# A change to a kernel

A Trainium2 kernel in Tile. Each change is traced through the code before it is run; then its result is given, and at the end why.

## The inputs

From the reference program:

~~~python
kernel_name = 'mk_seq_postln_d1_jaxref_r4_43dfb8'
~~~

The reference program's inputs, by name, type and shape:

~~~text
L0_attn_x: float32 [8, 1024, 256]
L0_attn_Wq: float32 [256, 1024]
L0_attn_bq: float32 [1024]
L0_attn_Wk: float32 [256, 1024]
L0_attn_bk: float32 [1024]
L0_attn_Wv: float32 [256, 1024]
L0_attn_bv: float32 [1024]
L0_attn_Wo: float32 [1024, 256]
L0_attn_bo: float32 [256]
L0_ffn_in_proj_w: float32 [768, 256]
L0_ffn_in_proj_b: float32 [768]
L0_ffn_out_proj_w: float32 [256, 256]
L0_ffn_out_proj_b: float32 [256]
L0_ffn_ln1_g: float32 [256]
L0_ffn_ln1_b: float32 [256]
L0_ffn_ln2_g: float32 [256]
L0_ffn_ln2_b: float32 [256]
L0_ffn_wg: float32 [256, 8]
L0_ffn_w1: float32 [8, 256, 1024]
L0_ffn_b1: float32 [8, 1024]
L0_ffn_w2: float32 [8, 1024, 256]
L0_ffn_b2: float32 [8, 256]
~~~

## The kernel

This version passes the check below. Parts that the changes do not touch are left out, as marked.

~~~python
from contextlib import ExitStack
import concourse.bass as bass
import concourse.tile as tile
from concourse import mybir
from concourse.masks import make_identity, make_upper_triangular
from concourse._compat import with_exitstack
FP = mybir.dt.float32
BF = mybir.dt.bfloat16
I32 = mybir.dt.int32
ET = mybir.EngineType
AF = mybir.ActivationFunctionType
ALU = mybir.AluOpType
AX = mybir.AxisListType
PSUM = bass.MemoryType.PSUM
P = 128
D = 256
DC = D // P
H1, C1 = 16, 64
HID = H1 * C1
L, N = 8, 1024
NT = L * N // P
NJ = N // P
# ... lines 23 to 28 stand in the diff
def fused_kernel(ctx: ExitStack, tc: tile.TileContext, a: dict, out: bass.AP):
    nc = tc.nc
    const = ctx.enter_context(tc.tile_pool(name="const", bufs=1))
    small = ctx.enter_context(tc.tile_pool(name="small", bufs=4))
    ident = const.tile([P, P], FP, name="ident")
    make_identity(nc, ident)
    mhalf = const.tile([P, 1], FP, name="mhalf")
# ... lines 36 to 44 stand in the diff
        mv = small.tile([P, 2], FP, name="mv")
        nc.vector.bn_aggr(out=mv, in_=st)
        ve = small.tile([P, 1], FP, name="ve")
        nc.gpsimd.tensor_scalar(ve, mv[:, 1:2], EPS, None, ALU.add)
        rs = small.tile([P, 1], FP, name="rs")
        nc.gpsimd.tensor_tensor(rs, ve, mhalf, ALU.pow)
# ... lines 51 to 61 stand in the diff
    NR = 4
    with (
        tc.tile_pool(name="aw", bufs=1) as wp,
        tc.tile_pool(name="ax", bufs=2) as xp,
        tc.tile_pool(name="ae", bufs=8) as ep,
        tc.tile_pool(name="aone", bufs=1) as op,
        tc.tile_pool(name="apair", bufs=3, space=PSUM) as pq,
        tc.tile_pool(name="aps", bufs=1, space=PSUM) as pps,
        tc.manual_schedule(),
    ):
        xT_d = a["xT"].rearrange("(c p) t -> p c t", p=P)
        x_d = a["x"].rearrange("(t p) d -> p t d", p=P)
        xT_of = {}
        def load(t):
            xT = xp.tile([P, DC, P], FP, name="xT")
            nc.sync.dma_start(xT, xT_d[:, :, t * P : (t + 1) * P])
            xT_of[t] = xT
        load(0)
        w, bias = {}, {}
        for n in ("k", "q", "v"):
            w[n] = wp.tile([P, DC, HID], FP, name=f"w{n}")
            nc.sync.dma_start(w[n], a[f"W{n}"].rearrange("(c p) f -> p c f", p=P))
        for n in ("k", "q"):
            bias[n] = wp.tile([P, HID], FP, name=f"b{n}")
            nc.scalar.dma_start(bias[n], a[f"b{n}"].partition_broadcast(P))
        nc.vector.tensor_scalar(bias["q"], bias["q"], C1**-0.5, None, ALU.mult)
        bv = wp.tile([P, HID // P], FP, name="bv")
        nc.scalar.dma_start(bv, a["bv"].rearrange("(c p) -> p c", p=P), allow_slow_non_contiguous=True)
        wo = wp.tile([P, HID // P, D], FP, name="wo")
        nc.sync.dma_start(wo, a["Wo"].rearrange("(c p) d -> p c d", p=P))
        bo = wp.tile([P, D], FP, name="bo")
        nc.scalar.dma_start(bo, a["bo"].partition_broadcast(P))
        sel = wp.tile([P, 4, 32], BF, name="sel")
        late = wp.tile([P, 32], BF, name="late")
        tri = ep.tile([P, 2, 512], FP, name="e")[:, 0, 0:P]
        nc.gpsimd.memset(tri, -MASKED)
        nc.gpsimd.affine_select(
            out=tri, in_=tri, pattern=[[-1, P]], compare_op=ALU.is_gt, fill=0.0, base=0, channel_multiplier=1
# ... lines 100 to 118 left out
        for i in range(2):
            Ls.append(wp.tile([P, 16, 4, 32], FP, name=f"L{i}"))
# ... lines 121 to 132 left out
        wait = mybir.DependencyInfo(mybir.DependencyClass.Sync, mybir.DependencyReason.DATA)
# ... lines 134 to 140 left out
            ps = pps.tile([P, 512], FP, name="ps")
# ... lines 142 to 148 left out
            ps = pps.tile([P, 512], FP, name="ps")
# ... lines 150 to 165 left out
        def spread_v(t, ww, part):
            src = state["vT", t].rearrange("p i (w u a b) -> p i w u a b", w=2, u=4, a=4)
# ... lines 168 to 179 left out
            ps = pps.tile([P, 512], FP, name="ps")
# ... lines 181 to 220 left out
        def gather(r):
            one = nc.gpsimd.memset(event, 0.0)
            for _, dma in state["moved"]:
                tc.add_manual_dep(one.ins, dma.ins.name, wait, reason="operands")
            state["ready", r % 2] = one, state["moved"]
        def scores(t, c, which):
# ... lines 227 to 229 left out
            pair = [pq.tile([P, 2, 512], FP, name="pair") for _ in range(2)]
# ... lines 231 to 245 left out
            for x, h in enumerate(heads):
                for u in range(4):
# ... lines 248 to 257 left out
                    tc.add_manual_dep(one.ins, ready.ins.name, wait, reason="operands")
                    for part, dma in moved:
                        if part is None or part == u:
                            tc.declare_no_dep(one.ins, dma.ins, reason="waited for by the event")
# ... lines 262 to 267 left out
        def sums(t, c, which):
# ... lines 269 to 272 left out
            for x in range(2):
                h = 2 * which + x
                dst = ps[:, x * 256 : (x + 1) * 256].rearrange("p (b i) -> p b i", b=4)
                for u in range(4):
                    nc.tensor.matmul(
# ... lines 278 to 282 left out
                        skip_group_check=True,
                    )
                for u in range(4):
                    nc.tensor.matmul(
# ... lines 287 to 291 left out
                        skip_group_check=True,
# ... lines 293 to 317 left out
        def turn(t, half):
# ... lines 319 to 321 left out
            ps = pps.tile([P, 512], FP, name="ps")
# ... lines 323 to 355 left out
        after = {4: ("-", turn, 0), 5: ("-", turn, 1)}
# ... lines 357 to 373 left out
        def side(t, job):
# ... lines 375 to 377 left out
            tt = t + {"+": 1, "": 0, "-": -1, "--": -2}[which]
# ... lines 379 to 395 left out
        before = None
        for t in range(NT + 1):
            live, more = t < NT, t + 1 < NT
            for c in range(8):
                if live:
                    scores(t, c, 2)
                if c % 2 == 1 and (live and c < 7 or more):
                    gather((c + 1) // 2 % 4)
                if before is not None:
                    sums(*before, 1)
                    before = None
                if c == 0 and more:
                    load(t + 1)
                if live and c % 2 == 0 and c < 6:
                    build(t, c // 2 + 1)
                elif c == 6 and more:
# ... lines 412 to 417 left out
                    scores(t, c, 0)
                side(t, between.get(c))
                if live:
                    scores(t, c, 1)
                    sums(t, c, 0)
                    before = (t, c)
                for job in fill_b.get(c, ()):
                    side(t, job)
# ... lines 426 to 432 stand in the diff
    NB = P // B
    with (
        tc.tile_pool(name="bw", bufs=1) as wp,
        tc.tile_pool(name="bgroup", bufs=2) as gp,
        tc.tile_pool(name="bx", bufs=3) as xp,
        tc.tile_pool(name="bwork", bufs=2) as kp,
        tc.tile_pool(name="bsc", bufs=2, space=PSUM) as p2,
        tc.tile_pool(name="bps", bufs=1, space=PSUM) as p1,
        tc.tile_pool(name="bfill", bufs=3, space=PSUM) as pf,
        tc.manual_schedule(),
    ):
        wi = wp.tile([P, DC, 3 * D], FP, name="wi")
        nc.scalar.dma_start(wi, a["in_wT"].rearrange("(c p) f -> p c f", p=P))
        bqk = wp.tile([P, 4], FP, name="bqk")
# ... lines 447 to 453 stand in the diff
        nc.sync.dma_start(wout, a["out_wT"].rearrange("(c p) f -> p c f", p=P))
        wg = wp.tile([P, DC, E], FP, name="wg")
# ... lines 456 to 466 stand in the diff
        nc.vector.memset(other, 0.0)
        for h in range(2):
# ... lines 469 to 479 stand in the diff
        def turn_x(j, l0):
            if l0 == 0:
                G["xT", j] = wp.tile([P, DC, NB, L, B], FP, name="xT")
                G["qk", j] = gp.tile([P, DC, 2, N], FP, name="qk")
            ps = pf.tile([P, 512], FP, name="fill")
            for l in range(2):
                for c in range(DC):
                    n = 2 * l + c
                    nc.tensor.transpose(
                        ps[:, n * P : (n + 1) * P], G["x", j][:, l0 + l, c * P : (c + 1) * P], ident
                    )
            for l in range(2):
                nc.vector.tensor_copy(
                    G["xT", j][:, :, :, l0 + l, :],
                    ps[:, l * D : (l + 1) * D].rearrange("p (c b n) -> p c b n", c=DC, n=B),
                )
        def project_qk(j, c, which, half):
            xT = G["xT", j].rearrange("p c b l n -> p c (b l n)")
            cols = slice(half * 512, half * 512 + 512)
            ch = which * DC + c
            ps = pf.tile([P, 512], FP, name="fill")
            for d in range(DC):
                nc.tensor.matmul(
                    ps, wi[:, d, ch * P : (ch + 1) * P], xT[:, d, cols], start=d == 0, stop=d == DC - 1
                )
            nc.scalar.activation(
                G["qk", j][:, c, which, cols],
                ps,
                AF.Identity,
                bias=bqk[:, ch : ch + 1],
                scale=1.0 if which else HW**-0.5,
            )
        def project_v(j, b0):
            xT = G["xT", j].rearrange("p c b l n -> p c b (l n)")
            if b0 == 0:
                G["v", j] = gp.tile([P, NB, D], FP, name="v")
            ps = pf.tile([P, 512], FP, name="fill")
# ... lines 517 to 531 left out
        def scores(j, c, ib):
# ... lines 533 to 535 left out
            for h in range(2):
                nc.tensor.matmul(
# ... lines 538 to 542 left out
                    skip_group_check=True,
                )
            for b in range(4):
                cols = slice((4 * ib + b) * P, (4 * ib + b + 1) * P)
                for h in range(2):
                    nc.tensor.matmul(
# ... lines 549 to 553 left out
                        skip_group_check=True,
# ... lines 555 to 561 left out
        def weights(state, half):
            sc, mx, s, sm = state
            for g in range(4 * half, 4 * half + 4):
                nc.scalar.activation(
# ... lines 566 to 568 left out
                    bias=mx[:, g : g + 1],
                    accum_out=sm[:, g : g + 1],
                )
        def normed(state):
            sc, mx, s, sm = state
            nc.vector.reciprocal(sm, sm)
            nc.vector.tensor_tensor(s, s, sm[:, :, None].to_broadcast([P, 8, P]), ALU.mult)
        def turn_s(state):
            pt, s = state[0], state[2]
# ... lines 578 to 582 left out
        def weighted(j, c, ib, sT):
            if c == 0 and ib == 0:
                G["oT", j] = gp.tile([P, DC, L, P], FP, name="oT")
            ps = pf.tile([P, 512], FP, name="fill")
            for b in range(4):
                for h in range(2):
                    ch = (2 * c + h) * HW
                    nc.tensor.matmul(
                        ps[h * HW : (h + 1) * HW, b * P : (b + 1) * P],
                        G["v", j][:, 4 * ib + b, ch : ch + HW],
# ... lines 593 to 595 left out
                        skip_group_check=True,
                    )
            nc.scalar.copy(
                G["oT", j][:, c, :, 64 * ib : 64 * ib + 64].rearrange("p l (b n) -> p b l n", n=B),
                ps.rearrange("p (b l n) -> p b l n", b=4, n=B),
            )
        def residual(j, l0):
            xb = kp.tile([P, 2, D], FP, name="xb")
            nc.gpsimd.tensor_tensor(
                xb, G["x", j][:, l0 : l0 + 2, :], rows["out_b"][:, None, :].to_broadcast([P, 2, D]), ALU.add
            )
            return xb
        def output(j, l0):
            xb = residual(j, l0)
            ps = pf.tile([P, 512], FP, name="fill")
            for l in range(2):
                for c in range(DC):
                    nc.tensor.matmul(
                        ps[:, l * D : (l + 1) * D],
                        G["oT", j][:, c, l0 + l, :],
                        wout[:, c, :],
                        start=c == 0,
                        stop=c == DC - 1,
                    )
            r = kp.tile([P, 2, D], FP, name="r")
            nc.vector.tensor_tensor(r, ps.rearrange("p (l d) -> p l d", l=2), xb, ALU.add)
# ... lines 622 to 634 stand in the diff
            for l in range(2):
                for c in range(DC):
                    n = 2 * l + c
                    nc.tensor.transpose(
                        ps[:, n * P : (n + 1) * P], y[:, l, c * P : (c + 1) * P], ident
                    )
            yT = kp.tile([P, 4, P], FP, name="yT")
            nc.scalar.copy(yT, ps)
            G["yT", j, l0] = yT
        def logits(j, l0):
            yT = G["yT", j, l0]
            ps = pf.tile([P, 512], FP, name="fill")
            for l in range(2):
                for c in range(DC):
                    nc.tensor.matmul(
                        ps[:, l * E : (l + 1) * E],
                        yT[:, 2 * l + c, :],
                        wg[:, c, :],
# ... lines 653 to 659 stand in the diff
            nc.sync.dma_start(w1, a["w1T"][e, f0 : f0 + 2 * P, :].rearrange("(c p) d -> p c d", p=P))
            w2 = kp.tile([P, 2, D], FP, name="w2")
            nc.sync.dma_start(w2, a["w2"][e, f0 : f0 + 2 * P, :].rearrange("(c p) d -> p c d", p=P))
            G["we", e, piece] = w1, w2
        def expert(e, piece):
            w1, w2 = G["we", e, piece]
            if piece == 0:
                G["pw", e] = p1.tile([P, 512], FP, name="pw")
            pw = G["pw", e]
            for i in range(2):
                fc = piece * 2 + i
                for d in range(DC):
                    nc.tensor.matmul(
                        pw[:, d * D : (d + 1) * D],
                        w1[:, i, d * P : (d + 1) * P],
                        w2[:, i, :],
                        start=fc == 0 and d == 0,
                        stop=fc == FC - 1,
                        skip_group_check=True,
                    )
                nc.vector.scalar_tensor_tensor(
                    acc[:, e, :], w2[:, i, :], b1[:, fc, e : e + 1], acc[:, e, :], ALU.mult, ALU.add
# ... lines 682 to 691 stand in the diff
            N = nxt < NJ
            O = prv >= 0
            X = 0 <= j < NJ
            def put(part, ok, fn, *args):
                if ok:
                    o[part].append((fn, *args))
# ... lines 698 to 708 stand in the diff
            put(0, N, project_qk, nxt, 0, 0, 0)
            put(1, O, normal, prv, 2)
            put(1, O, turn_y, prv, 0)
            put(1, O, output, prv, 4)
            put(1, N, project_qk, nxt, 0, 0, 1)
            put(1, O, logits, prv, 0)
            put(1, O, normal, prv, 4)
            put(1, O, turn_y, prv, 2)
            put(1, X, expert, j, 1)
            put(1, N, project_v, nxt, 0)
            put(1, O, logits, prv, 2)
            put(1, N, project_qk, nxt, 0, 1, 0)
            put(2, O, turn_y, prv, 4)
            put(2, O, output, prv, 6)
            put(2, N, project_qk, nxt, 0, 1, 1)
            put(2, O, logits, prv, 4)
            put(2, O, normal, prv, 6)
            put(2, X, expert, j, 2)
            put(2, N, project_v, nxt, 2)
            put(2, N, project_qk, nxt, 1, 0, 0)
            put(2, N, project_v, nxt, 4)
            put(3, O, turn_y, prv, 6)
# ... lines 731 to 738 stand in the diff
        for j in range(-1, NJ + 1):
            if j < 0:
                load_x(0)
                load_x(1)
            parts = fills(j)
            for n in range(4):
                work = list(parts[n])
                def some(k):
                    for _ in range(k):
                        if work and not (n == 0 and before and work[0][0] is output):
                            fn, *args = work.pop(0)
# ... lines 750 to 760 stand in the diff
                    some(1)
                    weights(st, 0)
                if before:
                    sT = turn_s(before[3])
                    some(2 if live else 0)
                if live:
                    weights(st, 1)
                    normed(st)
                if before:
                    weighted(*before[:3], sT)
                before = None
                some(len(work))
                if live:
# ... lines 774 to 1039 stand in the diff
    from concourse.bass_utils import run_bass_kernel_spmd as run
    v = {n: np.asarray(x) for n, x in inputs.items()}
    at = {n[len("L0_attn_") :]: x for n, x in v.items() if n.startswith("L0_attn_")}
    ff = {n[len("L0_ffn_") :]: x for n, x in v.items() if n.startswith("L0_ffn_")}
    x = at["x"].reshape(L * N, D)
    arrays = {
        "x": x,
        "xT": x.T,
# ... lines 1048 to 1051 left out
        "in_b_v": ff["in_proj_b"][2 * D :],
        "out_wT": ff["out_proj_w"].T,
        "out_b": ff["out_proj_b"],
# ... lines 1055 to 1058 left out
        **{n: ff[n] for n in ("wg", "ln1_g", "ln1_b", "ln2_g", "ln2_b")},
# ... lines 1060 to 1065 left out
    aps = {
        n[len("in_") :]: nc.dram_tensor(n, w.shape, mybir.dt.from_np(w.dtype), kind="ExternalInput").ap()
        for n, w in arrays.items()
    }
    out = nc.dram_tensor("out", (L * N, D), FP, kind="ExternalOutput").ap()
    with tile.TileContext(nc) as tc:
        fused_kernel(tc, aps, out)
    r = run(nc, [arrays], core_ids=[0])
    return r.results[0]["out"].reshape(L, N, D)
~~~

## The check

Each version is built for the chip and then run in the instruction-level simulator with its race detector on. The run must end, and the outputs must be finite and agree with the reference within bounds. A version can fail by a data race, a semaphore race, a deadlock, NaN or inf, wrong values, a read of memory that it has not written, or a refusal by the build. The simulator fills memory that was never written with NaN and refuses most reads of bytes that still belong to an earlier tile. Tile gives a tile its slot at its first write; tiles of one tag take their slots in the order in which the code first writes them, while other ready work may be reordered; a deadlock over slots is found when the kernel is built.

## Change 1, to the kernel above

~~~diff
--- before.py
+++ after.py
@@ -23,6 +23,7 @@
 E, FF = 8, 1024
 FC = FF // P
 CAP = L * N // E
+RW = 2 * D + 1
 EPS = 1e-5
 MASKED = 1e30
 @with_exitstack
@@ -36,9 +37,7 @@
     nc.gpsimd.memset(mhalf, -0.5)
     dram = ctx.enter_context(tc.tile_pool(name="dram", bufs=1, space=bass.MemoryType.DRAM))
     x1_d = dram.tile([L * N, D], FP, name="x1_d")
-    y1_d = dram.tile([L * N, D], FP, name="y1_d")
-    disp_d = dram.tile([2 * E * CAP, D], FP, name="disp_d")
-    moe_d = dram.tile([E * CAP + 1, D], FP, name="moe_d")
+    rows_d = dram.tile([L * N, RW], FP, name="rows_d")
     def norm_scalars(r):
         st = small.tile([P, 6], FP, name="st")
         nc.vector.bn_stats(out=st, in_=r)
@@ -51,11 +50,37 @@
         return mv[:, 0:1], rs
     phase_a(tc, a, ident, x1_d, norm_scalars)
     late = ctx.enter_context(tc.tile_pool(name="late", bufs=1))
-    w12 = late.tile([P, DC, E, D], FP, name="w12")
-    bias = late.tile([P, E, D], FP, name="bias")
-    lg = late.tile([P, NT, E], FP, name="lg")
-    phase_b(tc, a, ident, x1_d, y1_d, disp_d, w12, bias, lg, norm_scalars)
-    phase_c(tc, a, ident, x1_d, y1_d, disp_d, moe_d, w12, bias, lg, norm_scalars, out)
+    keep = {
+        "w12": late.tile([P, DC, E, D], FP, name="w12"),
+        "acc": late.tile([P, E, D], FP, name="acc"),
+        "hot": late.tile([P, E, NT], FP, name="hot"),
+        "gain": late.tile([P, D], FP, name="gain"),
+        "red": late.tile([P, NT], FP, name="red"),
+    }
+    constants(nc, late, keep)
+    nc.scalar.dma_start(keep["gain"], a["ln2_g"].partition_broadcast(P))
+    phase_b(tc, a, ident, x1_d, rows_d, keep, norm_scalars)
+    phase_c(tc, ident, rows_d, keep, out)
+def constants(nc, late, keep):
+    def new(name, shape):
+        keep[name] = late.tile(shape, FP, name=name)
+        return keep[name]
+    def count(name, shape, pattern, base, step):
+        nc.gpsimd.iota(
+            new(name, shape), pattern=pattern, base=base, channel_multiplier=step, allow_small_or_imprecise_dtypes=True
+        )
+    nc.gpsimd.memset(new("ones", [P, P]), 1.0)
+    make_upper_triangular(nc, new("before", [P, P]), val=1.0, diag=False)
+    rank = new("rank", [P, E])
+    for e in range(E):
+        nc.gpsimd.memset(rank[:, e : e + 1], float(E - e))
+    carry = new("carry", [P, E, NT])
+    nc.gpsimd.memset(carry, 1.0)
+    nc.gpsimd.memset(carry[:, :, 0:1], 0.0)
+    count("first", [P, E], [[CAP, E]], 0, 0)
+    count("place", [P, NT], [[P, NT]], 0, 1)
+    count("column", [P, P], [[1, P]], 0, 0)
+    nc.gpsimd.memset(new("quarter", [P, 1]), 0.25 * EPS)
 def phase_a(tc, a, ident, x1_d, norm_scalars):
     nc = tc.nc
     G = 4
@@ -426,7 +451,7 @@
                 side(t, after.get(c))
         normal(NT - 1)
         store(NT - 1)
-def phase_b(tc, a, ident, x1_d, y1_d, disp_d, w12, bias, lg, norm_scalars):
+def phase_b(tc, a, ident, x1_d, rows_d, keep, norm_scalars):
     nc = tc.nc
     HW = 64
     B = P // L
@@ -447,7 +472,7 @@
         nc.scalar.dma_start(bqk, a["in_b_qk"].rearrange("(c p) -> p c", p=P))
         nc.vector.tensor_scalar(bqk[:, 0:2], bqk[:, 0:2], HW**-0.5, None, ALU.mult)
         rows = {}
-        for n in ("in_b_v", "out_b", "ln1_g", "ln1_b"):
+        for n in ("in_b_v", "out_b", "ln1_g", "ln1_b", "ln2_b"):
             rows[n] = wp.tile([P, D], FP, name=f"row_{n}")
             nc.scalar.dma_start(rows[n], a[n].partition_broadcast(P))
         wout = wp.tile([P, DC, D], FP, name="wout")
@@ -456,11 +481,9 @@
         nc.sync.dma_start(wg, a["wg"].rearrange("(c p) e -> p c e", p=P))
         b1 = wp.tile([P, FC, E], FP, name="b1")
         nc.sync.dma_start(b1, a["b1T"].rearrange("(c p) e -> p c e", p=P))
-        acc = wp.tile([P, E, D], FP, name="acc")
+        w12, acc = keep["w12"], keep["acc"]
         nc.gpsimd.memset(acc, 0.0)
         nc.sync.dma_start(acc[0:1].rearrange("p e d -> p (e d)"), a["b2"].rearrange("(o e) d -> o (e d)", o=1))
-        ones = wp.tile([P, P], FP, name="ones")
-        nc.gpsimd.memset(ones, 1.0)
         rep = wp.tile([P, L, B], BF, name="rep")
         other = wp.tile([P, L, B], BF, name="other")
         nc.vector.memset(rep, 0.0)
@@ -469,11 +492,11 @@
             r = slice(h * HW, h * HW + B)
             nc.vector.tensor_copy(rep[r], ident[r, None, r].to_broadcast([B, L, B]))
             nc.vector.tensor_scalar(other[r], rep[r], -1.0, MASKED, ALU.add, ALU.mult)
-        zeros = wp.tile([P, 1024], FP, name="zeros")
-        nc.gpsimd.memset(zeros, 0.0)
         G = {}
         x1_v = x1_d.rearrange("(l j p) d -> j p l d", p=P, j=NJ)
-        y1_v = y1_d.rearrange("(l j p) d -> j p l d", p=P, j=NJ)
+        rows_v = rows_d.rearrange("(l j p) d -> j p l d", p=P, j=NJ)
+        hot_v = keep["hot"].rearrange("p e (l j) -> p j l e", j=NJ)
+        red_v = keep["red"].rearrange("p (l j) -> p j l", j=NJ)
         def load_x(j):
             G["x", j] = xp.tile([P, L, D], FP, name="x")
             nc.sync.dma_start(G["x", j], x1_v[j])
@@ -622,13 +645,18 @@
             G["r", j, l0] = r, [norm_scalars(r[:, l, :]) for l in range(2)]
         def normal(j, l0):
             r, sc = G["r", j, l0]
-            y = kp.tile([P, 2, D], FP, name="y")
+            yx = kp.tile([P, 2, 2 * D], FP, name="yx")
+            y = yx[:, :, :D]
             G["y", j, l0] = y
             for l in range(2):
                 nc.vector.tensor_scalar(y[:, l, :], r[:, l, :], sc[l][0], sc[l][1], ALU.subtract, ALU.mult)
+            both = [P, 2, D]
             for n, op in (("ln1_g", ALU.mult), ("ln1_b", ALU.add)):
-                nc.gpsimd.tensor_tensor(y, y, rows[n][:, None, :].to_broadcast([P, 2, D]), op)
-            nc.sync.dma_start(y1_v[j][:, l0 : l0 + 2, :], y)
+                nc.gpsimd.tensor_tensor(y, y, rows[n][:, None, :].to_broadcast(both), op)
+            nc.gpsimd.tensor_tensor(
+                yx[:, :, D:], G["x", j][:, l0 : l0 + 2, :], rows["ln2_b"][:, None, :].to_broadcast(both), ALU.add
+            )
+            nc.sync.dma_start(rows_v[j][:, l0 : l0 + 2, : 2 * D], yx)
         def turn_y(j, l0):
             y = G["y", j, l0]
             ps = pf.tile([P, 512], FP, name="fill")
@@ -653,7 +681,33 @@
                         start=c == 0,
                         stop=c == DC - 1,
                     )
-            nc.vector.tensor_copy(lg.rearrange("p (l j) e -> p l j e", j=NJ)[:, l0 : l0 + 2, j, :], ps[:, : 2 * E].rearrange("p (l e) -> p l e", l=2))
+            if l0 == 0:
+                G["lg", j] = kp.tile([P, L, E], FP, name="lg")
+            nc.vector.tensor_copy(
+                G["lg", j][:, l0 : l0 + 2, :], ps[:, : 2 * E].rearrange("p (l e) -> p l e", l=2)
+            )
+        def over_experts(v):
+            return v[:, :, None].to_broadcast([P, L, E])
+        def exps(j):
+            lg = G["lg", j]
+            top = kp.tile([P, L], FP, name="top")
+            nc.vector.tensor_reduce(top, lg, AX.X, ALU.max)
+            nc.vector.tensor_tensor(lg, lg, over_experts(top), ALU.subtract)
+            nc.scalar.activation(lg, lg, AF.Exp)
+        def choice(j):
+            lg = G["lg", j]
+            total = kp.tile([P, L], FP, name="total")
+            nc.vector.tensor_reduce(total, lg, AX.X, ALU.add)
+            nc.vector.reciprocal(total, total)
+            nc.vector.tensor_tensor(lg, lg, over_experts(total), ALU.mult)
+            gate = kp.tile([P, L, 1], FP, name="gate")
+            nc.vector.tensor_reduce(gate[:, :, 0], lg, AX.X, ALU.max)
+            nc.sync.dma_start(rows_v[j][:, :, 2 * D :], gate, allow_slow_non_contiguous=True)
+            rank = keep["rank"][:, None, :].to_broadcast([P, L, E])
+            nc.vector.tensor_tensor(lg, lg, over_experts(gate[:, :, 0]), ALU.is_equal)
+            nc.vector.tensor_tensor(lg, lg, rank, ALU.mult)
+            nc.vector.tensor_reduce(red_v[:, j], lg, AX.X, ALU.max)
+            nc.vector.tensor_tensor(hot_v[:, j], rank, over_experts(red_v[:, j]), ALU.is_equal)
         def load_expert(e, piece):
             f0 = piece * 2 * P
             w1 = kp.tile([P, 2, D], FP, name="w1")
@@ -682,10 +736,6 @@
                 )
             if piece == 3:
                 nc.scalar.copy(w12[:, :, e, :], pw.rearrange("p (c d) -> p c d", c=DC))
-        def expert_bias(e):
-            ps = pf.tile([P, 512], FP, name="fill")
-            nc.tensor.matmul(ps[:, :D], ones, acc[:, e, :], start=True, stop=True)
-            nc.scalar.copy(bias[:, e, :], ps[:, :D])
         def fills(j):
             o = [[], [], [], []]
             nxt, prv = j + 1, j - 1
@@ -698,11 +748,9 @@
             put(0, N, turn_x, nxt, 0)
             put(0, N, turn_x, nxt, 2)
             put(0, N, turn_x, nxt, 4)
-            put(0, not N and O, expert_bias, prv)
             put(0, not N and X, expert, j, 0)
             put(0, O, output, prv, 0)
             put(0, N, turn_x, nxt, 6)
-            put(0, N and O, expert_bias, prv)
             put(0, O, output, prv, 2)
             put(0, N and X, expert, j, 0)
             put(0, O, normal, prv, 0)
@@ -731,8 +779,10 @@
             put(3, N, project_qk, nxt, 1, 0, 1)
             put(3, N, project_v, nxt, 6)
             put(3, O, logits, prv, 6)
+            put(3, O, exps, prv)
             put(3, X, expert, j, 3)
             put(3, N, project_qk, nxt, 1, 1, 0)
+            put(3, O, choice, prv)
             put(3, N, project_qk, nxt, 1, 1, 1)
             return o
         before = None
@@ -750,11 +800,6 @@
                             fn(*args)
                 live = 0 <= j < NJ
                 if live:
-                    if n < 2:
-                        z = (2 * j + n) * 512
-                        nc.sync.dma_start(
-                            disp_d[z : z + 512, :].rearrange("(p r) d -> p (r d)", p=P), zeros
-                        )
                     load_expert(j, n)
                     c, ib = divmod(n, 2)
                     st = scores(j, c, ib)
@@ -774,266 +819,270 @@
                     before = j, c, ib, st
                 if n == 2 and 0 <= j and j + 2 < NJ:
                     load_x(j + 2)
-def phase_c(tc, a, ident, x1_d, y1_d, disp_d, moe_d, w12, bias, lg, norm_scalars, out):
+def phase_c(tc, ident, rows_d, keep, out):
     nc = tc.nc
     ST = CAP // P
-    SH = 4
+    Q = 4
+    NQ = NT // Q
     with (
         tc.tile_pool(name="cone", bufs=1) as op,
         tc.tile_pool(name="cwork", bufs=4) as kp,
-        ExitStack() as stage,
-        tc.manual_schedule(engines={ET.PE, ET.Activation, ET.DVE, ET.SP}),
+        tc.tile_pool(name="crow", bufs=5) as gp,
+        tc.tile_pool(name="cnorm", bufs=3) as np_,
+        tc.tile_pool(name="cp", bufs=3, space=PSUM) as pp,
+        tc.tile_pool(name="cq", bufs=4, space=PSUM) as pq,
+        tc.manual_schedule(),
     ):
-        pp = stage.enter_context(tc.tile_pool(name="cp", bufs=3, space=PSUM))
-        p2 = stage.enter_context(tc.tile_pool(name="cps", bufs=3, space=PSUM))
-        ya = op.tile([P, NT, D], FP, name="ya")
-        xa = op.tile([P, NT, D], FP, name="xa")
-        for h in range(8):
-            ts = slice(8 * h, 8 * h + 8)
-            nc.sync.dma_start(ya[:, ts, :], y1_d.rearrange("(t p) d -> p t d", p=P)[:, ts, :])
-        rows = {}
-        for n in ("ln2_g", "ln2_b"):
-            rows[n] = op.tile([P, D], FP, name=f"row_{n}")
-            nc.scalar.dma_start(rows[n], a[n].partition_broadcast(P))
-        ones = op.tile([P, P], FP, name="ones")
-        nc.gpsimd.memset(ones, 1.0)
-        before = op.tile([P, P], FP, name="before")
-        make_upper_triangular(nc, before, val=1.0, diag=False)
-        rank = op.tile([P, E], FP, name="rank")
-        for e in range(E):
-            nc.gpsimd.memset(rank[:, e : e + 1], float(E - e))
-        carry = op.tile([P, E, NT], FP, name="carry")
-        nc.gpsimd.memset(carry, 1.0)
-        nc.gpsimd.memset(carry[:, :, 0:1], 0.0)
-        spare = op.tile([P, NT], FP, name="spare")
-        nc.gpsimd.iota(
-            spare, pattern=[[P, NT]], base=E * CAP, channel_multiplier=1, allow_small_or_imprecise_dtypes=True
+        hot, red, first, place = keep["hot"], keep["red"], keep["first"], keep["place"]
+        flat = hot.rearrange("p e t -> p (e t)")
+        def new(name, shape=(P, NT)):
+            return op.tile(list(shape), FP, name=name)
+        def tt(o, x, y, alu):
+            nc.vector.tensor_tensor(o, x, y, alu)
+        p_in = pp.tile([P, 512], FP, name="ps")
+        nc.tensor.matmul(p_in, keep["before"], flat, start=True, stop=True)
+        p_tot = pp.tile([P, 512], FP, name="ps")
+        nc.tensor.matmul(p_tot, keep["ones"], flat, start=True, stop=True)
+        slot = new("slot")
+        nc.vector.tensor_scalar(slot, red, -float(CAP), float(E * CAP), ALU.mult, ALU.add)
+        carry = keep["carry"].rearrange("p e t -> p (e t)")
+        upto = new("upto", (P, E, NT))
+        nc.vector.tensor_tensor_scan(upto.rearrange("p e t -> p (e t)"), carry, p_tot, 0.0, ALU.mult, ALU.add)
+        run = new("run", (P, E * NT))
+        tt(run, upto.rearrange("p e t -> p (e t)"), p_tot, ALU.subtract)
+        tt(run, run, p_in, ALU.add)
+        tt(run, run, flat, ALU.mult)
+        loc = new("loc")
+        nc.vector.tensor_reduce(loc, run.rearrange("p (e t) -> p t e", e=E), AX.X, ALU.add)
+        over = new("over")
+        nc.vector.tensor_scalar(over, loc, float(CAP), None, ALU.is_ge)
+        p_over = pp.tile([P, 512], FP, name="ps")
+        nc.tensor.matmul(p_over[:, :NT], keep["before"], over, start=True, stop=True)
+        nc.tensor.matmul(p_over[:, NT : 2 * NT], keep["ones"], over, start=True, stop=True)
+        tt(slot, slot, loc, ALU.add)
+        count = new("count", (P, E))
+        nc.vector.tensor_copy(count, upto[:, :, NT - 1])
+        free = new("free", (P, E))
+        nc.vector.tensor_scalar(free, count, -1.0, float(CAP), ALU.mult, ALU.add)
+        nc.vector.tensor_scalar(free, free, 0.0, None, ALU.max)
+        skip = new("skip", (P, E))
+        nc.vector.tensor_tensor_scan(skip, keep["ones"][:, :E], free, 0.0, ALU.mult, ALU.add)
+        tt(skip, skip, free, ALU.subtract)
+        shift = new("shift", (P, 1 + E))
+        nc.vector.memset(shift[:, 0:1], 0.0)
+        tt(shift[:, 1:], count, first, ALU.add)
+        tt(shift[:, 1:], shift[:, 1:], skip, ALU.subtract)
+        jump = new("jump", (P, E))
+        tt(jump, shift[:, 1:], shift[:, :E], ALU.subtract)
+        other = new("other")
+        nc.vector.tensor_tensor_scan(
+            other, keep["ones"][:, :NT], p_over[:, NT : 2 * NT], 0.0, ALU.mult, ALU.add
         )
-        zero = op.tile([1, D], FP, name="zero")
-        nc.gpsimd.memset(zero, 0.0)
-        nc.sync.dma_start(moe_d[E * CAP : E * CAP + 1, :], zero)
+        tt(other, other, p_over[:, NT : 2 * NT], ALU.subtract)
+        tt(other, other, p_over[:, :NT], ALU.add)
+        steps = run.rearrange("p (t e) -> p t e", e=E)
         ALL = [P, NT, E]
-        def over_experts(v):
-            return v[:, :, None].to_broadcast(ALL)
-        red = op.tile([P, NT], FP, name="red")
-        nc.vector.tensor_reduce(red, lg, AX.X, ALU.max)
-        nc.vector.tensor_tensor(lg, lg, over_experts(red), ALU.subtract)
-        nc.scalar.activation(lg, lg, AF.Exp)
-        nc.vector.tensor_reduce(red, lg, AX.X, ALU.add)
-        nc.vector.reciprocal(red, red)
-        nc.vector.tensor_tensor(lg, lg, over_experts(red), ALU.mult)
-        gate = op.tile([P, NT], FP, name="gate")
-        nc.vector.tensor_reduce(gate, lg, AX.X, ALU.max)
-        rank_all = rank[:, None, :].to_broadcast(ALL)
-        nc.vector.tensor_tensor(lg, lg, over_experts(gate), ALU.is_equal)
-        nc.vector.tensor_tensor(lg, lg, rank_all, ALU.mult)
-        nc.vector.tensor_reduce(red, lg, AX.X, ALU.max)
-        hot = op.tile([P, E, NT], FP, name="hot")
-        hot_t = hot.rearrange("p e t -> p t e")
-        nc.vector.tensor_tensor(hot_t, rank_all, over_experts(red), ALU.is_equal)
-        flat = hot.rearrange("p e t -> p (e t)")
-        p_in = pp.tile([P, 512], FP, name="ps")
-        nc.tensor.matmul(p_in, before, flat, start=True, stop=True)
-        p_tot = pp.tile([P, 512], FP, name="ps")
-        nc.tensor.matmul(p_tot, ones, flat, start=True, stop=True)
-        run = op.tile([P, E * NT], FP, name="run")
-        nc.vector.tensor_tensor_scan(
-            run, carry.rearrange("p e t -> p (e t)"), p_tot, 0.0, ALU.mult, ALU.add
+        tt(steps, other[:, :, None].to_broadcast(ALL), skip[:, None, :].to_broadcast(ALL), ALU.is_ge)
+        tt(steps, steps, jump[:, None, :].to_broadcast(ALL), ALU.mult)
+        total = new("total")
+        nc.vector.tensor_reduce(total, steps, AX.X, ALU.add)
+        tt(other, other, total, ALU.add)
+        tt(other, other, slot, ALU.subtract)
+        tt(other, other, over, ALU.mult)
+        tt(slot, slot, other, ALU.add)
+        high = new("high")
+        nc.vector.tensor_scalar(high, slot, 1.0 / P, -(P - 1) / (2.0 * P), ALU.mult, ALU.add)
+        nc.vector.tensor_scalar(high, high, 8388608.0, None, ALU.add)
+        nc.vector.tensor_scalar(high, high, -8388608.0, None, ALU.add)
+        low = new("low")
+        nc.vector.scalar_tensor_tensor(low, high, -float(P), slot, ALU.mult, ALU.add)
+        K = 8
+        p_tok = pq.tile([P, 512], FP, name="pr")
+        column = keep["column"]
+        for k in range(NT // K):
+            ts = slice(K * k, K * k + K)
+            is_low = np_.tile([P, K, P], FP, name="is_low")
+            tt(
+                is_low,
+                low[:, ts, None].to_broadcast([P, K, P]),
+                column[:, None, :].to_broadcast([P, K, P]),
+                ALU.is_equal,
+            )
+            is_high = np_.tile([P, K, NT], FP, name="is_high")
+            tt(
+                is_high,
+                high[:, ts, None].to_broadcast([P, K, NT]),
+                column[:, None, :NT].to_broadcast([P, K, NT]),
+                ALU.is_equal,
+            )
+            nc.gpsimd.tensor_tensor(is_high, is_high, place[:, ts, None].to_broadcast([P, K, NT]), ALU.mult)
+            for i in range(K):
+                t = K * k + i
+                nc.tensor.matmul(
+                    p_tok[:, :NT], is_low[:, i, :], is_high[:, i, :], start=t == 0, stop=t == NT - 1
+                )
+        token = op.tile([P, NT], I32, name="token")
+        nc.vector.tensor_copy(token, p_tok[:, :NT])
+        valid = new("valid", (P, E, ST))
+        tt(
+            valid,
+            place[:, None, :ST].to_broadcast([P, E, ST]),
+            count[:, :, None].to_broadcast([P, E, ST]),
+            ALU.is_lt,
         )
-        nc.vector.tensor_tensor(run, run, p_tot, ALU.subtract)
-        nc.vector.tensor_tensor(run, run, p_in, ALU.add)
-        nc.vector.tensor_tensor(run, run, flat, ALU.mult)
-        loc = op.tile([P, NT], FP, name="loc")
-        nc.vector.tensor_reduce(loc, run.rearrange("p (e t) -> p t e", e=E), AX.X, ALU.add)
-        keep = op.tile([P, NT], FP, name="keep")
-        nc.vector.tensor_scalar(keep, loc, float(CAP), None, ALU.is_lt)
-        nc.vector.tensor_scalar(red, red, -float(CAP), float(E * CAP), ALU.mult, ALU.add)
-        nc.vector.tensor_tensor(loc, loc, red, ALU.add)
-        place = op.tile([P, NT], FP, name="place")
-        nc.vector.tensor_tensor(place, loc, spare, ALU.subtract)
-        nc.vector.tensor_tensor(place, place, keep, ALU.mult)
-        nc.vector.tensor_tensor(place, place, spare, ALU.add)
-        to = op.tile([P, NT], I32, name="to")
-        nc.vector.tensor_copy(to, place)
-        nc.vector.tensor_scalar(loc, loc, -float(E * CAP), None, ALU.add)
-        nc.vector.tensor_tensor(loc, loc, keep, ALU.mult)
-        nc.vector.tensor_scalar(loc, loc, float(E * CAP), None, ALU.add)
-        back = op.tile([P, NT], I32, name="back")
-        nc.vector.tensor_copy(back, loc)
-        nc.vector.tensor_tensor(gate, gate, keep, ALU.mult)
-        wait = mybir.DependencyInfo(mybir.DependencyClass.Sync, mybir.DependencyReason.DATA)
+        valid = valid.rearrange("p e s -> p (e s)")
+        st = {}
+        moments = {}
         scattered = []
-        for t in range(NT):
-            one = nc.gpsimd.indirect_dma_start(
-                out=disp_d,
-                out_offset=bass.IndirectOffsetOnAxis(ap=to[:, t : t + 1], axis=0),
-                in_=ya[:, t, :],
-                in_offset=None,
-            )
-            for other in scattered:
-                tc.declare_no_dep(one.ins, other.ins, reason="rows of their own")
-            scattered.append(one)
-        disp_v = disp_d.rearrange("(e s p) d -> e p s d", p=P, s=SH)
-        moe_v = moe_d[0 : E * CAP, :].rearrange("(e s p) d -> e p s d", p=P, s=SH)
-        NH = E * ST // SH
-        ahead = {}
-        ep = stage.enter_context(tc.tile_pool(name="cexp", bufs=3))
-        def load(eh):
-            xe = ep.tile([P, SH, D], FP, name="xe")
-            got = nc.sync.dma_start(xe, disp_v[eh])
-            for other in scattered:
-                tc.add_manual_dep(got.ins, other.ins.name, wait, reason="slots of all tokens")
-            ahead[eh] = xe
-        def turned(eh, s):
-            xe = ahead[eh]
-            pt = p2.tile([P, 512], FP, name="pt")
+        gap = op.tile([1, 1], FP, name="gap")
+        def gather(q, i):
+            if i == 0:
+                st["g", q] = gp.tile([P, Q, RW], FP, name="g")
+            t = Q * q + i
+            nc.gpsimd.indirect_dma_start(
+                out=st["g", q][:, i, :],
+                out_offset=None,
+                in_=rows_d,
+                in_offset=bass.IndirectOffsetOnAxis(ap=token[:, t : t + 1], axis=0),
+            )
+        def turned(q, pair):
+            g = st["g", q]
+            pt = pp.tile([P, 512], FP, name="ps")
             for i in range(2):
                 for c in range(DC):
                     n = 2 * i + c
                     nc.tensor.transpose(
-                        pt[:, n * P : (n + 1) * P], xe[:, s + i, c * P : (c + 1) * P], ident
-                    )
-            xT = ep.tile([P, 4, P], FP, name="xT")
+                        pt[:, n * P : (n + 1) * P], g[:, 2 * pair + i, c * P : (c + 1) * P], ident
+                    )
+            xT = kp.tile([P, 4, P], FP, name="xT")
             nc.scalar.copy(xT, pt)
-            return xT
-        load(0)
-        load(1)
-        pairs = [(eh, s) for eh in range(NH) for s in range(0, SH, 2)]
-        following = turned(*pairs[0])
-        for n, (eh, s) in enumerate(pairs):
-            e = eh * SH // ST
-            xT = following
-            if n + 1 < len(pairs):
-                following = turned(*pairs[n + 1])
-            ts = slice(4 * eh, 4 * eh + 4)
-            xs = xa[:, ts, :]
-            if s == 0:
-                if eh + 2 < NH:
-                    load(eh + 2)
-                nc.sync.dma_start(xs, x1_d.rearrange("(t p) d -> p t d", p=P)[:, ts, :])
-                oe = ep.tile([P, SH, D], FP, name="oe")
-            ps = pp.tile([P, 512], FP, name="ps")
+            st["xT", q, pair] = xT
+        def product(q, pair):
+            e = Q * q // ST
+            xT = st["xT", q, pair]
+            pr = pq.tile([P, 512], FP, name="pr")
+            nc.tensor.matmul(
+                pr.rearrange("p (i d) -> p i d", i=2),
+                keep["ones"],
+                keep["acc"][:, e, None, :].to_broadcast([P, 2, D]),
+                start=True,
+                stop=False,
+                skip_group_check=True,
+            )
             for i in range(2):
                 for c in range(DC):
                     nc.tensor.matmul(
-                        ps[:, i * D : (i + 1) * D],
+                        pr[:, i * D : (i + 1) * D],
                         xT[:, 2 * i + c, :],
-                        w12[:, c, e, :],
-                        start=c == 0,
+                        keep["w12"][:, c, e, :],
+                        start=False,
                         stop=c == DC - 1,
-                    )
-            nc.vector.tensor_tensor(
-                oe[:, s : s + 2, :],
-                ps.rearrange("p (i d) -> p i d", i=2),
-                bias[:, e, None, :].to_broadcast([P, 2, D]),
-                ALU.add,
-            )
-            if s + 2 == SH:
-                nc.sync.dma_start(moe_v[eh], oe)
-                nc.vector.tensor_tensor(
-                    xs, xs, rows["ln2_b"][:, None, :].to_broadcast([P, 4, D]), ALU.add
+                        skip_group_check=True,
+                    )
+            st["pr", q, pair] = pr
+        def spread(q, k, i, row):
+            turn = q + 1 + k
+            if turn not in moments:
+                moments[turn] = kp.tile([P, 2, Q, 2], FP, name="mv"), set()
+            moments[turn][1].add(k)
+            s6 = kp.tile([P, 6], FP, name="s6")
+            nc.vector.bn_stats(out=s6, in_=row)
+            nc.vector.bn_aggr(out=moments[turn][0][:, k, i, :], in_=s6)
+        def blend(q, pair):
+            g, pr = st["g", q], st["pr", q, pair]
+            if pair == 0:
+                st["gate", q] = kp.tile([P, Q], FP, name="gate")
+                tt(st["gate", q], g[:, :, 2 * D], valid[:, Q * q : Q * q + Q], ALU.mult)
+                st["z", q] = np_.tile([P, Q, D], FP, name="z")
+            z = st["z", q]
+            for i in (2 * pair, 2 * pair + 1):
+                nc.vector.scalar_tensor_tensor(
+                    z[:, i, :],
+                    pr[:, (i % 2) * D : (i % 2 + 1) * D],
+                    st["gate", q][:, i : i + 1],
+                    g[:, i, :D],
+                    ALU.mult,
+                    ALU.add,
                 )
-        out_d = out.rearrange("(t p) d -> p t d", p=P)
-        Q = 4
-        st = {}
-        half = op.tile([P, 1], FP, name="half")
-        nc.gpsimd.memset(half, -0.5)
-        eps = op.tile([P, Q], FP, name="eps")
-        nc.gpsimd.memset(eps, EPS)
-        scale = {}
-        stage.close()
-        gp = stage.enter_context(tc.tile_pool(name="cg", bufs=4))
-        np_ = stage.enter_context(tc.tile_pool(name="cn", bufs=2))
-        dp = stage.enter_context(tc.tile_pool(name="cd", bufs=2))
-        ps = stage.enter_context(tc.tile_pool(name="cm", bufs=2, space=PSUM))
-        def fetch(q):
-            g = gp.tile([P, Q, D], FP, name="g")
-            for i in range(Q):
-                t = Q * q + i
-                nc.gpsimd.indirect_dma_start(
-                    out=g[:, i, :],
-                    out_offset=None,
-                    in_=moe_d,
-                    in_offset=bass.IndirectOffsetOnAxis(ap=back[:, t : t + 1], axis=0),
-                )
-            st["g", q] = g
-        def gates(q):
-            dg = dp.tile([P, Q, P], FP, name="dg")
-            for i in range(Q):
-                t = Q * q + i
-                nc.scalar.activation(dg[:, i, :], ident, AF.Copy, scale=gate[:, t : t + 1])
-            st["dg", q] = dg
-        def mix(name, q):
-            m = ps.tile([P, Q, D], FP, name=f"m{name}")
-            for i in range(Q):
-                t = Q * q + i
-                if name == "a":
-                    left, first, second = st["dg", q][:, i, :], st["g", q], ya
-                else:
-                    left, first, second = ident, st["n", q], xa
-                nc.tensor.matmul(
-                    m[:, i, :], left, first[:, i, :], start=i % 2 == 0, stop=False, skip_group_check=True
-                )
-                nc.tensor.matmul(
-                    m[:, i, :], ident, second[:, t, :], start=False, stop=True, skip_group_check=True
-                )
-            st[name, q] = m
-        def stats(name, q):
-            k, turn = ("ab".index(name), q + (1, 3)["ab".index(name)])
-            m = st[name, q]
-            mv = kp.tile([P, Q, 2], FP, name=f"mv{name}")
-            for i in range(Q):
-                s6 = kp.tile([P, 6], FP, name="s6")
-                nc.vector.bn_stats(out=s6, in_=m[:, i, :])
-                nc.vector.bn_aggr(out=mv[:, i, :], in_=s6)
-            if turn not in scale:
-                scale[turn] = kp.tile([P, 2, Q], FP, name="scale"), []
-            nc.vector.tensor_tensor(scale[turn][0][:, k, :], mv[:, :, 1], eps, ALU.add)
-            scale[turn][1].append(k)
-            st["mv" + name, q] = mv, scale[turn][0][:, k, :]
-        def power(turn):
-            if turn in scale:
-                rs, ks = scale[turn]
-                rs = rs[:, min(ks) : max(ks) + 1, :]
-                nc.gpsimd.tensor_tensor(rs, rs, half[:, 0:1, None].to_broadcast(list(rs.shape)), ALU.pow)
-        def offset(name, q):
-            mv, rs = st["mv" + name, q]
-            nm = kp.tile([P, Q], FP, name=f"nm{name}")
-            nc.vector.scalar_tensor_tensor(nm, mv[:, :, 0], -1.0, rs, ALU.mult, ALU.mult)
-            st["nm" + name, q] = nm, rs
-        def normed(name, q):
-            m, (nm, rs) = st[name, q], st["nm" + name, q]
-            n = np_.tile([P, Q, D], FP, name=f"n{name}")
+                spread(q, 0, i, z[:, i, :])
+        def roots(turn):
+            if turn in moments:
+                mv, ks = moments[turn]
+                mv = mv[:, min(ks) : max(ks) + 1]
+                h = kp.tile([P, 2, Q], FP, name="h")[:, : len(ks)]
+                nc.scalar.activation(h, mv[:, :, :, 1], AF.Sqrt, bias=keep["quarter"], scale=0.25)
+                st["h", turn] = mv, h, min(ks)
+        def scales(turn):
+            if turn in moments:
+                mv, h, k0 = st["h", turn]
+                n = mv.shape[1]
+                ve = kp.tile([P, 2, Q], FP, name="ve")[:, :n]
+                rs = kp.tile([P, 2, Q], FP, name="rs")[:, :n]
+                nm = kp.tile([P, 2, Q], FP, name="nm")[:, :n]
+                nc.vector.reciprocal(rs, h)
+                nc.vector.scalar_tensor_tensor(ve, mv[:, :, :, 1], EPS, rs, ALU.add, ALU.mult)
+                nc.vector.scalar_tensor_tensor(ve, ve, 0.25, h, ALU.mult, ALU.add)
+                nc.vector.reciprocal(rs, ve)
+                nc.vector.scalar_tensor_tensor(nm, mv[:, :, :, 0], -1.0, rs, ALU.mult, ALU.mult)
+                for k in range(n):
+                    st["scale", k0 + k, turn - 1 - k0 - k] = rs[:, k], nm[:, k]
+        def normed(k, q):
+            src, dst = st["zn"[k], q], np_.tile([P, Q, D], FP, name="no"[k])
+            rs, nm = st["scale", k, q]
             for i in range(Q):
                 nc.scalar.activation(
-                    n[:, i, :], m[:, i, :], AF.Identity, bias=nm[:, i : i + 1], scale=rs[:, i : i + 1]
+                    dst[:, i, :], src[:, i, :], AF.Identity, bias=nm[:, i : i + 1], scale=rs[:, i : i + 1]
                 )
-            if name == "a":
-                st["n", q] = n
-            else:
-                nc.sync.dma_start(out_d[:, Q * q : Q * q + Q, :], n)
-        def gain(q):
+            st["no"[k], q] = dst
+        def join(q):
             n = st["n", q]
-            nc.vector.tensor_tensor(n, n, rows["ln2_g"][:, None, :].to_broadcast([P, Q, D]), ALU.mult)
-        NQ = NT // Q
+            tt(n, n, keep["gain"][:, None, :].to_broadcast([P, Q, D]), ALU.mult)
+            tt(n, n, st["g", q][:, :, D : 2 * D], ALU.add)
+            for i in range(Q):
+                spread(q, 1, i, n[:, i, :])
+        def scatter(q, i):
+            t = Q * q + i
+            if scattered:
+                nc.gpsimd.memset(gap, 0.0)
+            one = nc.gpsimd.indirect_dma_start(
+                out=out,
+                out_offset=bass.IndirectOffsetOnAxis(ap=token[:, t : t + 1], axis=0),
+                in_=st["o", q][:, i, :],
+                in_offset=None,
+            )
+            for others in scattered:
+                tc.declare_no_dep(one.ins, others.ins, reason="rows of their own")
+            scattered.append(one)
         order = [
-            ((fetch,), -2),
-            ((gain,), 2),
-            ((mix, "a"), 0),
-            ((stats, "a"), 0),
-            ((offset, "a"), 1),
-            ((offset, "b"), 3),
-            ((gates,), -1),
-            ((normed, "a"), 1),
-            ((normed, "b"), 3),
-            ((mix, "b"), 2),
-            ((stats, "b"), 2),
+            (gather, -2, 0),
+            (gather, -2, 1),
+            (gather, -2, 2),
+            (roots, None),
+            (turned, -1, 0),
+            (turned, -1, 1),
+            (product, -1, 0),
+            (product, -1, 1),
+            (blend, 0, 0),
+            (scales, None),
+            (normed, 1, 0),
+            (blend, 0, 1),
+            (normed, 2, 1),
+            (join, 1),
+            (scatter, 2, 0),
+            (gather, -2, 3),
+            (scatter, 2, 1),
+            (scatter, 2, 2),
+            (scatter, 2, 3),
         ]
-        for q in range(-2, NQ + 3):
-            power(q)
-            for (fn, *name), d in order:
-                if 0 <= q - d < NQ:
-                    fn(*name, q - d)
+        for r in range(-2, NQ + 2):
+            for fn, d, *args in order:
+                if d is None:
+                    fn(r)
+                elif 0 <= r - d < NQ:
+                    if fn is normed:
+                        fn(*args, r - d)
+                    else:
+                        fn(r - d, *args)
 def kernel(**inputs):
     import numpy as np
     import concourse.bacc as bacc
~~~

### Trace

1. The hunks, in order.
   - `RW = 2 * D + 1` = 513.
   - DRAM `y1_d`, `disp_d` and `moe_d` go; `rows_d` [8192, 513] comes.
   - Pool `late` gains `acc`, `hot`, `gain`, `red` and the tiles of `constants`: `ones`, `before`, `rank`, `carry`, `first`, `place`, `column`, `quarter`.
   - Phase b: new row `ln2_b`; `acc` moves to `keep`; `ones` and `zeros` go; new views `rows_v`, `hot_v`, `red_v`.
   - `normal` writes `yx` [P, 2, 512] and stores it.
   - `logits` writes a per-group `lg`; `exps` and `choice` are new; `expert_bias` goes.
   - The zeroing DMAs of `disp_d` go.
   - Phase c is rewritten: a slot for every token, an inverse table `token`, gathers by slot, products, two norms, and scatters to `out`.

2. `x` lifetime. `normal(prv, l0)` now reads `G["x", j]`, last at l0=6 in part 2. Pool `bx` has 3 slots, so `load_x(j + 2)` takes the slot of x[j-1], which is prv. That load is coded at n == 2 after `some(len(work))`, so the part-2 readers are already issued and tracked. For j=3 the load of x[5] follows the last read of x[2]. Closed.

3. Routing per group. `logits` fills `lg` at l0 = 0, 2, 4, 6, and `exps` follows `put(3, O, logits, prv, 6)`. `choice` comes later in the same part. It stores `gate` to column 512 of `rows_d`, while `yx` stores columns 0 to 511. prv runs over 0 to 7, because j goes to NJ = 8, so `hot`, `red` and all 513 columns are fully written. The token index l*1024 + j*128 + p gives t = 8l + j, matching `(l j)`. Closed.

4. Space. In phase c, `crow` takes 5 × 2052 × 4 = 41,040 bytes before padding. `cnorm` holds is_low 4 KiB, is_high 2 KiB, z, n and o 4 KiB each, three times, 54 KiB. `late` is about 31 KiB and xT takes 8 KiB. This is well under the roughly 208 KiB usable. PSUM uses 3 + 4 = 7 banks of 8. Closed.

5. Slot arithmetic. `red` = 8 - e, so `slot` = 8192 - 1024(8 - e) = 1024e. The scan restarts at each expert because `carry` is 0 at t = 0. `upto - p_tot + p_in` is the exclusive rank, and `loc` picks the token's own expert. Each vector instruction has one PSUM input, as the Trainium skill's PSUM page requires. In `p_over` the second `start=True` clears bits, not data, and the first group is already complete, so both halves stay readable.

6. Overflow. Are the free slots filled exactly once? For overflow rank n, the jumps with skip_e ≤ n telescope to count_e + first_e - skip_e at the last such e. Adding n lands in that expert's free range. With free_e = 0 the following expert has the same skip and supersedes it; for e = 7 with free 0, skip_7 equals the total and exceeds every n. So `slot` is a permutation of 0..8191, and slots 0 to 31 are always occupied.

7. Split into high and low. The lines are `nc.vector.tensor_scalar(high, slot, 1.0 / P, -(P - 1) / (2.0 * P), ALU.mult, ALU.add)`, then add 8388608.0, then add -8388608.0. Does this round to the integer slot // 128?
   - Middle trip, slot 300: 2.34375 - 0.49609375 = 1.84765625. At 2^23 and above the fp32 spacing is 1, so the sum is 8388610 and high = 2. low = 300 - 256 = 44. Correct.
   - Last, slot 8191: 63.9921875 - 0.49609375 = 63.49609375, so high = 63 and low = 127. Correct.
   - First, slot 0: the value is -0.49609375. The sum 8388607.50390625 lies below 2^23, where fp32 spacing is 0.5. It rounds to 8388607.5, and subtraction leaves high = -0.5.
   - Slot 31: (62 - 127)/256 = -0.25390625. The sum is 8388607.74609375, nearest 8388607.5, and high = -0.5.
   - Slot 32: -0.24609375 rounds to 8388608, and high = 0. Correct.
   The tiles are FP, and the Trainium skill's VectorE page gives fp32 internal compute. A wider intermediate would round to the same values on the write. The fault covers exactly slots 0 to 31.

8. Following it into the table. For slots 0 to 31, `low` = 64 + slot, which matches some column. `high` = -0.5 is compared with `column[:, None, :NT]`, the integers 0 to 63, and matches none. So `is_high` is all zero for these 32 tokens. The matmul chain into `p_tok[:, :NT]` adds nothing at (partition 0..31, column 0), and no other slot has that pair. Those entries of `token` become 0, after the start at t == 0 overwrote `p_tok[:, :NT]`. Nothing is read unwritten there and every index is in bounds.

9. Following it to the output. `gather(0, 0)` fetches row 0 of `rows_d` on partitions 0 to 31, and those values are finite. `scatter(0, 0)` writes row 0 of `out` from them. The real tokens of slots 0 to 31 appear in no `token` entry, except token 0 if it is one of them. At least 31 rows of `out` are therefore named by no scatter. `scatter` holds the only writes of `out` in phase c; phases a and b are not given `out`. These rows keep the fill of never-written memory, NaN.

10. Duplicates. Row 0 is named by several partitions of one scatter, and perhaps by another scatter under `declare_no_dep(... "rows of their own")`. The DMA page warns that destination indices must be unique within one DMA. That is a second consequence of the same fault. Whether a detector resolves rows of an indirect write is not shown, so it ranks below the unwritten rows.

11. The root. h = sqrt(0.25(v + eps)) = s/2. `ve` = 0.25(v + eps)/h + h = s, and its reciprocal is 1/s. `quarter` holds 0.25·EPS. Closed.

12. Pipeline. blend(q) at r = q records turn q+1. scales(q+1) runs before `normed(0, q)`. join(q) at r = q+1 records turn q+2, used by `normed(1, q)` at r = q+2. The last r is NQ+1 = 17, which serves q = 15. The row slot of q is gathered at r = q-2 and last read by join at q+1, four turns with five buffers. Closed.

13. Product. The `start=True` bias matmul covers 2 × 256 = 512 columns. The following `start=False` matmuls add on the set bits. Columns match and `acc` is complete. Closed.

14. Weighing. The rounding constant fails for slots 0 to 31 on every schedule and every input, because every slot is occupied. Nothing in the build or pool rotation stops the run sooner. The forecast is NaN in output rows that are never written; wrong finite values would show only if `out` began with finite contents.

Verdict before the run: it produces NaN or inf (chance of passing: 4 in 100).

### Result

The version produced NaN or inf.

~~~text
output 0 (8, 1024, 256): relative error nan (under 2e-2 is asked for); farthest at (0, 7, 0): nan for 0.5175392627716064; 8192 of 2097152 elements are not finite
~~~

## Trying a fix

Steps 7 to 9 found this fault. The 8192 non-finite elements are 32 rows of 256, one for each of slots 0 to 31, and (0, 7, 0) lies in one such row. The rounding constant needs unit fp32 spacing on both sides, which 8388608.0 lacks below.

~~~diff
--- before.py
+++ after.py
@@ -893,6 +893,6 @@
         high = new("high")
         nc.vector.tensor_scalar(high, slot, 1.0 / P, -(P - 1) / (2.0 * P), ALU.mult, ALU.add)
-        nc.vector.tensor_scalar(high, high, 8388608.0, None, ALU.add)
-        nc.vector.tensor_scalar(high, high, -8388608.0, None, ALU.add)
+        nc.vector.tensor_scalar(high, high, 12582912.0, None, ALU.add)
+        nc.vector.tensor_scalar(high, high, -12582912.0, None, ALU.add)
         low = new("low")
         nc.vector.scalar_tensor_tensor(low, high, -float(P), slot, ALU.mult, ALU.add)
~~~

12582912 is 1.5 times 2^23, so sums from 12582911.5 to 12582975.5 all have spacing 1. The fraction never reaches a half, so `high` is slot // 128 for slots 0 to 8191, and slot 0 gives 0. All 8192 tokens then enter `token` once, which also ends the repeated row 0. No tile, order or space changes. The small remaining risk is a wrong value that the NaN hid. Chance of passing: 94 in 100.

The patched version passed the check.

The run confirms that every element is finite and within bounds, with no race reported; the patched version was not run on a chip. The patch cures the fault: all slots from 0 to 8191 get their own entry of `token`. It gives up no overlap and no part of the change, and adds no order. No other printed line rounds this way. The forecast's value that the NaN might have hidden did not show.

## Why change 1 failed

The rule is fp32 arithmetic: a rounding constant must keep the sum where the spacing is 1, for negative inputs too. The Trainium skill's VectorE page gives fp32 internal compute. Before the change `to` and `back` were copied from whole-number slots, and no split into `high` and `low` existed.

A chip would be harmed too (not run): the missed rows would hold stale memory, and row 0 would be named repeatedly, which the DMA page warns against.

The trace in hindsight. The forecast of NaN was right. Step 7 decided it, by testing slots 0, 31 and 32 as well as a middle and the last slot; recounted, its values hold.

Step 14's "wrong finite values would show only if `out` began with finite contents" holds for the verdict, since the NaN of the unwritten rows decides it. As a statement about the contents of `out` it leaves out row 0, which is also written by 32 duplicate lanes of `scatter(0, 0)`, computed with expert 0. Where token 0 belongs to another expert, that write of row 0 is finite and wrong, and token 0's own scatter writes row 0 again later.

The result settles step 9's doubt between 31 and 32 rows. All 32 are missing, so token 0 was not among slots 0 to 31. Step 10's duplicates produced no reported race.

To carry over. When a change rounds by adding and subtracting a large fp32 constant, test the smallest inputs, negative ones included: 2^23 leaves spacing 0.5 just below it, while 1.5 · 2^23 rounds to integers on both sides.
